# A change to a kernel

A Trainium2 kernel in raw Bass. Each change is traced through the code before it is run; then its result is given, and at the end why.

## The inputs

From the reference program:

~~~python
kernel_name = 'mk_hybrid_d1_jaxref_r8_3c020f'
~~~

The reference program's inputs, by name, type and shape:

~~~text
L0_attn_a_hidden_states: float32 [4, 512, 128]
L0_attn_a_rms1_w: float32 [128]
L0_attn_a_rms2_w: float32 [128]
L0_attn_a_in_proj_w: float32 [128, 512]
L0_attn_a_conv_w: float32 [256, 1, 4]
L0_attn_a_conv_b: float32 [256]
L0_attn_a_x_proj_w: float32 [256, 96]
L0_attn_a_dt_proj_w: float32 [64, 256]
L0_attn_a_dt_proj_b: float32 [256]
L0_attn_a_A_log: float32 [256, 16]
L0_attn_a_D_skip: float32 [256]
L0_attn_a_out_proj_w: float32 [256, 128]
L0_attn_a_router_w: float32 [128, 8]
L0_attn_a_Wg: float32 [8, 128, 512]
L0_attn_a_Wu: float32 [8, 128, 512]
L0_attn_a_Wd: float32 [8, 512, 128]
L0_attn_b_W_dq: float32 [64, 128]
L0_attn_b_W_uq: float32 [128, 64]
L0_attn_b_W_dkv: float32 [64, 128]
L0_attn_b_W_uk: float32 [128, 64]
L0_attn_b_W_uv: float32 [128, 64]
L0_attn_b_W_o: float32 [128, 128]
L0_ffn_w_gate: int32 [384, 128]
L0_ffn_w_up: int32 [384, 128]
L0_ffn_w_down: int32 [128, 384]
~~~

## The kernel

This version passes the check below. Parts that the changes do not touch are left out, as marked.

~~~python
from contextlib import ExitStack
import concourse.bass as bass
from concourse import mybir
F32 = mybir.dt.float32
BF16 = mybir.dt.bfloat16
F32R = mybir.dt.float32r
I32 = mybir.dt.int32
U32 = mybir.dt.uint32
ALU = mybir.AluOpType
ACT = mybir.ActivationFunctionType
AX = mybir.AxisListType.X
P = 128
EPS = 1e-5
NEG = -1.0e38
class Chain:
    def __init__(self, eng, sem):
        self.eng, self.sem, self.n = eng, sem, 0
    def link(self, ins):
        self.n += 1
        ins.then_inc(self.sem, 1)
        self.eng.wait_ge(self.sem, self.n)
def build(nc, x_in, rms1_w, rms2_w, in_proj_w, conv_w, conv_b, x_proj_w, dt_proj_w, dt_proj_b,
          A_log, D_skip, out_proj_w, router_w, Wg, Wu, Wd, W_dq, W_uq, W_dkv, W_uk, W_uv, W_o,
          w_gate, w_up, w_down, out):
    NB, L, D = x_in.shape
    NT = NB * L // P
    TB = L // P
    DI = in_proj_w.shape[1] // 2
    CT = DI // P
    NS = A_log.shape[1]
    DC = conv_w.shape[2]
    RK = dt_proj_w.shape[0]
    NE, _, FF = Wg.shape
    FT = FF // P
    HID = w_gate.shape[0]
    HT = HID // P
    QL, KVL = W_dq.shape[0], W_dkv.shape[0]
    NH, HS = 16, D // 16
    HG = 4
    HB = 2
    HL = HB * L
    QS = float(HS) ** -0.5
    DQ = 1.0 / 127.0
# ... lines 44 to 47 left out
    with ctx:
        def sb(name, shape, dt=F32):
            return ctx.enter_context(nc.sbuf_tensor(name, shape, dt))
        def sem(name):
            return ctx.enter_context(nc.semaphore(name))
        ps = ctx.enter_context(nc.psum_tensor("ps", [P, 8, 512], F32))
        def bank(k, n=1):
            return ps[:, k, :] if n == 1 else ps[:, k:k + n, :]
        x = sb("x", [P, NT, D])
        r = sb("r", [P, NT, D])
        NROW = D + 2
# ... lines 59 to 81 left out
        LATE = 16 * L
        SPARE = 32
        HIDDEN_AT = 32 * 1024 - SPARE
        LATE_AT = HIDDEN_AT + 2 * HT * L
        ARENA = LATE_AT + LATE
# ... lines 87 to 122 left out
        bc3 = carve([HL], BF16)
# ... lines 124 to 130 left out
        RING, STATES, SUMS, BS = 3, 3, 4, 3
# ... lines 132 to 139 left out
        bs = carve([BS, L])
        cp = carve([L])
        dBx = carve([RING, CT, L])
        TH = NT // 2
        NBLK = TH * 2 + NE - 1
        YR = 4
        CH = (0, 3, 8, 13, 18, NBLK)
# ... lines 147 to 164 left out
        dts = carve([HB, L])
        at[0] = ARENA - 3 * NE * FF
        wgu = carve([NE, 2, FF])
# ... lines 168 to 178 left out
        QR = 7 * HS
        MR = QR + 3
        SL = 3
# ... lines 182 to 220 left out
        wst = carve([2, 2, FF])
        gt = carve([2, TB, 2, D])
        assert at[0] <= 11 * 1024 - SPARE + 2 * (2 * (NH // 2) * L) // 2
        xg = (xg0, xg1)
        gtl = ot[:, :, :].rearrange("p u l -> p (u l)").rearrange("p (b j k d) -> p b j k d", b=2, j=TB, k=2)
        got = (gt[:, 0], gt[:, 1], gtl[:, 0], gtl[:, 1])
        NTOK = HB * L
        moe_rows = [nc.dram_tensor(f"moe_rows{h}", [NBLK * P, NROW], F32).ap() for h in range(2)]
        moe_out = [nc.dram_tensor(f"moe_out{h}", [2 * (NTOK + NBLK * P), D], F32).ap() for h in range(2)]
        def kslot(b):
            return (SL - 1 - b) % SL
        s_x = [sem(f"x_loaded{b}") for b in range(NB)]
        s_w = sem("mamba_weights_loaded")
        s_aw = sem("attn_ffn_weights_loaded")
        s_out = sem("out_stored")
        s_dch = sem("dve_chain")
        s_ach = sem("act_chain")
        s_pch = sem("pool_chain")
        s_const = sem("constants_ready")
# ... lines 240 to 251 left out
        s_cv = sem("conv_done")
        s_cd = sem("conv_on_dve_done")
        s_cc = sem("conv_on_dve_step")
        s_xc = sem("xc_ready")
        s_pj = sem("x_proj_done")
        s_dts = sem("dt_ready")
        s_bc3 = sem("bc_split_ready")
        s_dtp = sem("dt_proj_done")
        s_v = sem("softplus_input_ready")
        s_aexp = sem("exp_A_ready")
        s_ones = [sem(f"ones_placed{b}") for b in range(SL)]
        s_vpad = sem("value_padding_ready")
        s_rows = sem("one_and_zero_rows_ready")
        s_kz = sem("key_rows_cleared")
        s_rs = sem("reciprocal_sum_ready")
        s_u = sem("softplus_log_ready")
        s_dl = sem("delta_ready")
        s_dx = sem("dx_ready")
        s_bps = sem("b_broadcast_done")
        s_cps = sem("c_broadcast_done")
        s_bs = sem("b_copied")
        s_da = sem("dA_ready")
        s_dbx = sem("dBx_ready")
        s_scan = sem("scan_done")
        s_hc = sem("hC_ready")
        s_cp = sem("c_copied")
        s_hp = sem("hC_on_pool_ready")
        s_ys = sem("y_summed")
        s_yg = sem("y_gated")
        s_op = sem("out_proj_done")
# ... lines 282 to 289 left out
        s_wu = sem("up_weights_loaded")
        s_wd = sem("down_weights_loaded")
        s_wg = sem("gate_weights_loaded")
# ... lines 293 to 348 left out
        def wait(eng, s, n):
            if not isinstance(n, int) or n > 0:
                eng.wait_ge(s, n)
        def tiles(b):
            return slice(TB * b, TB * b + TB)
        max_rows = bank(7).bitcast(BF16)[0:6 * (NH // 4), 0:L]
        def ffn_input(p, b):
            return (xT[:, 0, :], xT[:, 1, :], xE[:, 0:L], xT[:, 0, :])[b] if p else h2T[:, b, :]
        def o_bank(b, qt):
            return 6 if b == NB - 1 and qt % 2 else 7
        def tiles_of(h):
            return slice(2 * TB * h, 2 * TB * h + 2 * TB)
        def state_of(b, n):
            return b * NS + n
        ON_POOL, POOL_LAG, SUM_LAG = ((1, 3, 6, 8, 11, 13), (1, 3, 6, 8, 11, 13), (5, 10), (1, 3, 6, 8, 11, 13)), 2, 2
        NST = NB * NS
# ... lines 365 to 372 left out
        def pool_count(g):
            return len([p for p in on_pool if p <= g])
        def dve_count(g):
            return len([d for d in on_dve if d <= g])
        def mamba_in(h, c):
            return h2T[:, HB + c, :] if h else xT[:, c, :]
# ... lines 379 to 387 left out
        def turn(rows, cols=P):
            turn.n += 1
            k = [turn.n - 1 - g.start for g in PREPS if g.start < turn.n <= g.stop][0]
            return ps[0:rows, 7, k * P:k * P + cols]
        turn.n = 0
        PREPS = [slice(0, 4), slice(4, 8), slice(8, 11), slice(11, 14), slice(14, 15), slice(15, 17)]
        prep = []
        for src, dst in ((0, wgT), (1, wuT), (2, None)):
# ... lines 396 to 408 left out
        NPREP = len(prep)
        turns = (((0, 0, 0), (0, 2, P)), ((1, 0, 0), (1, 2, P)), ((0, 1, 0), (1, 1, 2 * P)), ((0, 3, 0),), ((1, 3, 0),))
        TURNS = len(turns)
        PAIRS, UNITS, LAG = NH // 2, (NH // 4) * TB, 2
        HP = PAIRS // 2
        uses = {"qk": "qk_rest", "o_turn": "o_add"}
        PATTERN = (("maxima", 0, "use", "maxima", 1, "maxima", "values", "short"),
# ... lines 416 to 420 left out
        steps, later, use = [], [], []
# ... lines 422 to 479 left out
        NITEM = len(items)
        before = [("o_turn", last, 0), ("o_turn", last, 1)] + later
# ... lines 482 to 486 left out
        def item(*what):
            return items.index(what)
        def tile_number(p, b, f):
            return (p * NB + b - 2) * HT + f
        assert PREPS[-1].stop == NPREP
        def attend(parts, events):
            for name, *args in events:
                if name in parts:
                    parts[name](*args)
        @block.sync
        def _(sp):
            for b in range(NB):
                sp.dma_start(x[:, tiles(b), :], xd[b]).then_inc(s_x[b], 16)
            sp.wait_ge(s_w, 16 * len(loads))
            for dst, src in (
                (wint[:, 0, :].rearrange("p (t d) -> p t d", t=HT), w_gate.rearrange("(t p) d -> p t d", p=P)),
# ... lines 503 to 505 left out
                (auk[:, 0:KVL], W_uk), (auv[:, 0:KVL], W_uv), (ao[:, :], W_o),
            ):
                sp.dma_start(dst, src).then_inc(s_aw, 16)
            sp.dma_start(wde[:, :, :].rearrange("p e (t d) -> p e t d", t=FT),
                         Wd.rearrange("e (t p) d -> p e t d", p=P)).then_inc(s_wd, 16)
            sp.wait_ge(s_zr, 1)
            for h in range(2):
                sp.dma_start(moe_rows[h].rearrange("(p q) d -> p q d", p=P),
                             blank).then_inc(s_zf, 16)
            sp.wait_ge(s_cv, NB)
            sp.wait_ge(s_cd, NB)
            sp.wait_ge(s_dtp, CT * NB)
            sp.dma_start(wgu[:, :, 0, :], Wg.rearrange("e p f -> p e f")).then_inc(s_wg, 16)
            sp.dma_start(wgu[:, :, 1, :], Wu.rearrange("e p f -> p e f")).then_inc(s_wu, 16)
            def load_blocks(h):
                sp.wait_ge(s_op, NB)
                sp.wait_ge(s_sc[h], 16 * 2 * TH)
                for q in range(len(CH) - 1):
                    sp.dma_start(xg[h][:, CH[q]:CH[q + 1], :],
                                 moe_rows[h][CH[q] * P:CH[q + 1] * P, :].rearrange("(b p) d -> p b d", p=P)
                                 ).then_inc(s_xg[h][q], 16)
            def load_outputs(b):
                h, c = divmod(b, HB)
                for k in range(YR):
                    sp.wait_ge(s_yst[k], 16 * len([i for i in range(NBLK * (h + 1)) if i % YR == k]))
                sp.dma_start(got[b], moe_out[h][2 * c * L:2 * (c + 1) * L, :].rearrange(
                    "(j p k) d -> p j k d", p=P, k=2)).then_inc(s_ga[b], 16)
            load_blocks(0)
            load_blocks(1)
            def place_ones(b):
                sp.wait_ge(s_rows, 1)
                sp.wait_ge(s_kz, b + 1)
                for r in range(2):
                    sp.dma_start(kz[64 * r + QR:64 * r + MR, kslot(b), r, :, :],
                                 onesr[0:3, :].unsqueeze(1).to_broadcast([3, PAIRS, L])).then_inc(s_ones[b], 16)
            def place_zeros(b):
                if b == 2:
                    sp.wait_ge(s_fu, tile_number(0, NB - 1, HT - 1) + 1)
                for r in range(2):
                    sp.dma_start(qq[64 * r + QR:64 * r + 64, b % SL, :, :],
                                 zeror[0:64 - QR, :].unsqueeze(1).to_broadcast([64 - QR, PAIRS, L])
                                 ).then_inc(s_qz[b], 16)
            def place(b, w, parts):
                g = kslot(b) if w else b % SL
                for n, part in enumerate(((0, 0, 1, 0, 2, 1, 1), (0, 1, 0, 2, 0, 1, 2))[w]):
                    if part in parts:
                        for r in range(2):
                            rows = slice(64 * r + HS * n, 64 * r + HS * n + HS)
                            sp.dma_start(kz[rows, g, r, :, :] if w else qq[rows, g, :, :],
                                         qp[64 * r:64 * r + 64, w, part, :]).then_inc(s_qk[b][w], 16)
            def place_first(b, w):
                if b >= SL:
                    sp.wait_ge(s_s2, 2 * UNITS * (b - SL + 1))
                if w == 0 and b:
                    if b < SL:
                        place_ones(b)
                    place_zeros(b)
                sp.wait_ge(s_qh, 2 * b + w + 1)
                place(b, w, (0,))
            def place_rest(b, w):
                sp.wait_ge(s_qp, 2 * (2 * b + w) + 2)
                place(b, w, (1, 2))
# ... lines 568 to 582 left out
        def _(pool):
            G = nc.gpsimd
# ... lines 585 to 620 left out
            def powers(col, width):
                asked[0] += 1
                pool.wait_ge(s_var, asked[0])
                G.tensor_tensor(small[:, 2, col:col + width], small[:, 1, col:col + width],
                                neghalf[:, col:col + width], ALU.pow).then_inc(s_rstd, 1)
            for h in range(HB):
                powers(2 * TB * h, 2 * TB)
                powers(2 * TB * h, 2 * TB)
            pool.wait_ge(s_aw, 16 * 9)
            G.tensor_copy(wflt[:, :, :], wint[:, :, :]).then_inc(s_wflt, 1)
            def scatter(h, t, k):
                pool.wait_ge(s_sl, h + 1)
                pool.wait_ge(s_zf, 32)
                G.indirect_dma_start(moe_rows[h], bass.IndirectOffsetOnAxis(ap=slotu[:, h, k, t:t + 1], axis=0),
                                     nbr[:, t // TB, t % TB, :], None).then_inc(s_sc[h], 16)
            def put_block(i):
                h, k = divmod(i, NBLK)
                pool.wait_ge(s_yb, i + 1)
                pool.wait_ge(s_dst, h + 1)
                G.indirect_dma_start(moe_out[h], bass.IndirectOffsetOnAxis(ap=target[:, h, k:k + 1], axis=0),
                                     yb[:, i % YR, :], None).then_inc(s_yst[i % YR], 16)
            for h in range(HB):
                pool.wait_ge(s_dl, HB * h + 1)
                G.tensor_tensor(dx[:, :, 0:L], delta[:, :, 0:L], xc[:, :, 0:L], ALU.mult).then_inc(s_dx, 1)
                for c in range(HB):
                    cs = slice(c * L, c * L + L)
                    pool.wait_ge(s_dx, HB * h + c + 1)
                    for n in range(NS):
                        g = state_of(HB * h + c, n)
                        pool.wait_ge(s_bs, g + 1)
                        if g < RING:
                            pool.wait_ge(s_zf, 32)
                        wait(pool, s_scan, CT * (g - RING + 1))
                        G.tensor_tensor(dBx[:, g % RING, :, :], dx[:, :, cs],
                                        bs[:, g % BS, :].unsqueeze(1).to_broadcast([P, CT, L]),
                                        ALU.mult).then_inc(s_dbx, 1)
                        if c == 0 and n == NS - 4:
                            pool.wait_ge(s_dl, HB * h + HB)
                            G.tensor_tensor(dx[:, :, L:HL], delta[:, :, L:HL], xc[:, :, L:HL], ALU.mult).then_inc(s_dx, 1)
                        p = g - POOL_LAG
                        if p in on_pool:
                            m = pool_count(p)
                            pool.wait_ge(s_cp, m)
                            pool.wait_ge(s_scan, CT * p + CT)
                            k = sums.index(p)
                            wait(pool, s_ys, k - SUMS + 1)
                            G.tensor_tensor(hC[:, k % SUMS, :, :], hst[:, p % STATES, :, :],
                                            cp[:, :].unsqueeze(1).to_broadcast([P, CT, L]),
# ... lines 669 to 673 left out
            def clear_keys(b):
                G.memset(kz[:, kslot(b), :, :, :].rearrange("p r j l -> p (r j l)").bitcast(F32), 0.0).then_inc(s_kz, 1)
            def clear_values(b):
                v1 = vv[:, b].rearrange("p t h w -> p (t h) w")
                ch.link(G.memset(v1, 0.0))
                G.memset(v1[:, :, HS:HS + 1], 1.0).then_inc(s_vpad, 1)
            pool.wait_ge(s_op, NB)
            G.memset(onesr[:, :], 1.0)
            G.memset(zeror[:, :], 0.0).then_inc(s_rows, 1)
            def norm(b):
                powers(TB * b, TB)
            def add_output(b, qt):
                pool.wait_ge(s_yn, b * TB + qt + 1)
                G.tensor_tensor(x[:, TB * b + qt, :], x[:, TB * b + qt, :], yn[:, qt, :], ALU.add).then_inc(s_ya, 1)
            def split_qk(b, w):
                n = 2 * b + w
                pool.wait_ge(s_qr, n + 1)
                if b:
                    pool.wait_ge(s_qk[b - 1][w], 16 * 14)
                G.tensor_copy(qp[:, w, 1, :], qr[:, w, :]).then_inc(s_qp, 1)
                pool.wait_ge(s_qp, 2 * n + 1)
                G.tensor_tensor(qp[:, w, 2, :], qr[:, w, :], qp[:, w, 1, :], ALU.subtract).then_inc(s_qp, 1)
            def split_max(b, q):
                k, n = b % 2, 2 * b + q
                pool.wait_ge(s_mx, (2 * b + q + 1) * HP * TURNS)
                wait(pool, s_mt, n - 3)
                js = slice(HP * q, HP * q + HP)
                src, rest = nm[:, k, :, :, js], nr[:, k, :, :, js]
                first, second, third = (m3[:, k, q, :, :, c, :] for c in range(3))
                ch.link(G.tensor_copy(first, src))
                ch.link(G.tensor_tensor(rest, src, first, ALU.subtract))
                ch.link(G.tensor_copy(second, rest))
                G.tensor_tensor(third, rest, second, ALU.subtract).then_inc(s_m3, 1)
# ... lines 707 to 731 left out
        def _(act):
            S = nc.scalar
# ... lines 734 to 739 left out
            def mamba_input(h, c, k):
                act.wait_ge(s_tr, HB * h + c + 1)
                S.activation(mamba_in(h, c), bank(k), ACT.Copy, scale=w1c[:, 0:1]).then_inc(s_xT, 1)
            for c in range(HB):
                mamba_input(0, c, c)
            def moe_input(b):
                act.wait_ge(s_tr2, b + 1)
                S.activation(h2T[:, b, :], bank((4, 5, 7, 7)[b]), ACT.Copy, scale=w2c[:, 0:1]).then_inc(s_h2T, 1)
            def logits(h):
                act.wait_ge(s_rt, h + 1)
                S.copy(wtok[:, tiles_of(h), :],
                       ps[:, 7 * h, 0:2 * TB * NE].rearrange("p (t e) -> p t e", e=NE)).then_inc(s_rx, 1)
            def router_exp(h):
                act.wait_ge(s_rs2, h + 1)
                S.activation(wtok[:, tiles_of(h), :], wtok[:, tiles_of(h), :], ACT.Exp).then_inc(s_re, 1)
            for h in range(HB):
                if h:
                    act.wait_ge(s_op, HB * h)
                for c in range(HB):
                    b = HB * h + c
                    banks = ((2, 3, 4, 5), (6, 7, 0, 1))[c]
                    for e in range(CT):
                        act.wait_ge(s_ip, 4 * b + e + 1)
                        S.copy(xip[:, c, e, 4:4 + L], bank(banks[e])).then_inc(s_xi, 1)
                    for e in range(CT):
                        act.wait_ge(s_ip, 4 * b + 2 + e + 1)
# ... lines 766 to 775 left out
                            moe_input(1)
                        else:
                            for k in range(HB):
                                mamba_input(1, k, 4 + k)
                if h:
                    logits(h - 1)
                for c in range(HB):
                    b = HB * h + c
                    act.wait_ge(s_pj, b + 1)
                    S.copy(dts[0:RK, c, :], ps[0:RK, (4, 0)[c], :]).then_inc(s_dts, 1)
                S.preload_act_table_set("natural_log_exp_and_others")
                if h:
                    router_exp(h - 1)
                for c in range(HB):
                    b = HB * h + c
                    act.wait_ge(s_v, b + 1)
                    ch.link(S.activation(u[:, c, :, :], u[:, c, :, :], ACT.Exp))
                    S.activation(u[:, c, :, :], u[:, c, :, :], ACT.Ln, bias=1.0).then_inc(s_u, 1)
                def copy_b(g):
                    act.wait_ge(s_bps, g + 1)
                    wait(act, s_dbx, g - BS + 1)
                    S.copy(bs[:, g % BS, :], bank(4 + g % 2)).then_inc(s_bs, 1)
                def copy_c(g):
                    act.wait_ge(s_cps, g + 1)
                    wait(act, s_hp, pool_count(g) - 1)
                    S.copy(cp[:, :], bank(2 + g % 2)).then_inc(s_cp, 1)
                def decay(g, n, c, e):
                    wait(act, s_scan, CT * (g - 1) + e + 1)
                    S.activation(bank(6 + e), delta[:, e, c * L:c * L + L], ACT.Exp,
                                 scale=aneg[:, e, n:n + 1]).then_inc(s_da, 1)
                first = state_of(HB * h, 0)
                copy_b(first)
                copy_b(first + 1)
                for c in range(HB):
                    act.wait_ge(s_dl, HB * h + c + 1)
                    for n in range(NS):
                        g = state_of(HB * h + c, n)
                        decay(g, n, c, 0)
                        if g + 2 < first + HB * NS:
                            copy_b(g + 2)
                        decay(g, n, c, 1)
                        if g in on_pool:
                            copy_c(g)
            def prep_copies(q):
                act.wait_ge(s_wp, PREPS[q].stop)
                for n, (src, _, _, _, dst, _) in list(enumerate(prep))[PREPS[q]]:
                    if n in (NPREP - 2, NPREP - 6):
                        S.activation(dst.rearrange("p (r d j) -> p j r d", r=2, d=HS),
                                     src.rearrange("p (j r d) -> p j r d", r=2, d=HS), ACT.Copy,
                                     scale=QS if n == NPREP - 2 else 1.0).then_inc(s_wpc, 1)
                    else:
                        S.copy(dst, src).then_inc(s_wpc, 1)
            S.preload_act_table(ACT.Silu)
            def turn(b):
                act.wait_ge(s_at, b + 1)
                wait(act, s_av, b)
                S.copy(xA[:, 0:L], bank(7)).then_inc(s_axT, 1)
            def first_part(b, w):
                act.wait_ge(s_aq, 2 * b + w + 1)
                if b:
                    act.wait_ge(s_qk[b - 1][w], 16 * 14)
                S.copy(qp[:, w, 0, :], bank(7)).then_inc(s_qh, 1)
            def vals(b):
                act.wait_ge(s_av, b + 1)
                act.wait_ge(s_vpad, b + 1)
                S.copy(vv[:, b, :, :, 0:HS], bank(7).rearrange("p (t h d) -> p t h d", t=TB, d=HS)).then_inc(s_vv, 1)
            def place_max(b, q):
                n = 2 * b + q
                act.wait_ge(s_mt, n + 1)
                if b:
                    act.wait_ge(s_mp[b - 1][q], 32)
                S.copy(mrow[0:6 * HP, q, :], max_rows).then_inc(s_mr, 1)
                act.wait_ge(s_mr, n + 1)
                for r in range(2):
                    act.dma_start(qq[64 * r + QR:64 * r + MR, b % SL, HP * q:HP * q + HP, :],
                                  mrow[3 * HP * r:3 * HP * (r + 1), q, :]).then_inc(s_mp[b][q], 16)
            def exps(c, q):
                kt = c % TB
                if q == 0:
                    wait(act, s_pv, c - 1)
                act.wait_ge(s_s2, 2 * c + q + 1)
                S.activation(pt[:, c % 2, 2 * q:2 * q + 2, kt * P:L], ps[:, 2 * q:2 * q + 2, kt * P:L],
                             ACT.Exp).then_inc(s_ex, 1)
            def outputs(c):
                if c % TB == TB - 1:
                    b, n = c // UNITS, c // TB
                    act.wait_ge(s_pv, c + 1)
                    wait(act, s_ott, b * TB)
                    S.copy(ot[:, n % 4, :], bank(6)).then_inc(s_ot, 1)
            def f_turn(p, b):
                act.wait_ge(s_ft, p * NB + b + 1)
                S.copy(ffn_input(p, b), bank(7)).then_inc(s_fxT, 1)
            parts = dict(f_turn=f_turn, turn=turn, qk=first_part, vals=vals, place_max=place_max, scores=exps, values=outputs,
                         h2turn=lambda c: moe_input(HB + c), route=lambda: logits(1), top_a=lambda: router_exp(1), prep=prep_copies)
            def tile_silu(n):
                act.wait_ge(s_fg, n + 1)
                wait(act, s_fh, n - 1)
                S.activation(fsg[:, n % 2, :], bank(n % 2), ACT.Silu, scale=DQ).then_inc(s_fs, 1)
            def ramp_tile(b, f):
                tile_silu(tile_number(0, b, f))
                if (b, f) == (NB - 1, HT - 1):
                    S.preload_act_table(ACT.Exp)
            parts["tile"] = ramp_tile
            def block_input(i):
                act.wait_ge(s_xt, i + 1)
                if i > 1:
                    act.wait_ge(s_u2, item("block", i - 2) + 1)
                S.activation(xh[:, i % 2, :], ps[:, 5, 0:P], ACT.Copy,
                             scale=w2c[:, 0:1]).then_inc(s_xh, 1)
            def block_weights(i):
                h, k = divmod(i, NBLK)
                if k == 0:
                    act.wait_ge(s_eb, h + 1)
                expert = S.value_load(ebt[0:1, h, k:k + 1], min_val=0, max_val=NE - 1)
                if i == 0:
                    act.wait_ge(s_op, NB)
                    act.wait_ge(s_wg, 16)
                    act.wait_ge(s_wu, 16)
                if i > 1:
                    act.wait_ge(s_u2, item("block", i - 2) + 1)
                S.copy(wst[:, i % 2, :, :].rearrange("p g f -> p (g f)"),
                       wgu[:, bass.ds(expert, 1), :, :].rearrange("p o g f -> p (o g f)")).then_inc(s_ws, 1)
            block_weights(0)
            block_input(0)
            block_weights(1)
            block_input(1)
            for m, what in enumerate(items):
# ... lines 903 to 919 left out
        def _(dve):
            V = nc.vector
            ch = Chain(dve, s_dch)
            count = {"var": 0}
            def moments(src, b, n=TB):
                t0 = TB * b
                for j in range(n):
                    last = V.bn_stats(stats[:, t0 + j, :], src[:, t0 + j, :])
                ch.link(last)
                for j in range(n):
                    last = V.bn_aggr(mv[:, t0 + j, :], stats[:, t0 + j, :])
                ch.link(last)
            def power(n):
                count["var"] += 1
                n.then_inc(s_var, 1)
                dve.wait_ge(s_rstd, count["var"])
            def normalise(dst, src, t, rcol):
                return V.tensor_scalar(dst, src, mv[:, t, 0:1], rcol, ALU.subtract, ALU.mult)
            for c in range(HB):
# ... lines 939 to 976 left out
            def top_a(h):
                sl = tiles_of(h)
                dve.wait_ge(s_rx, h + 1)
                ch.link(V.tensor_reduce(m8[:, sl], wtok[:, sl, :], AX, ALU.max))
                V.tensor_tensor(wtok[:, sl, :], wtok[:, sl, :], m8[:, sl].unsqueeze(2).to_broadcast([P, TH, NE]),
                                ALU.subtract).then_inc(s_rs2, 1)
# ... lines 983 to 1023 left out
            def rank_bank(h):
                return ps[:, (1, 7)[h], 0:(TH + 1) * NE].rearrange("p (t e) -> p t e", e=NE)
            input_norm(1)
            for h in range(HB):
                for c in range(HB):
# ... lines 1029 to 1032 left out
                    for k in range(1, DC):
                        dve.wait_ge(s_cc, (DC - 1) * b + k)
                        V.scalar_tensor_tensor(acc, xip[:, c, 1, 1 + k:1 + k + L], convw[:, 1, k:k + 1], acc,
                                               ALU.mult, ALU.add).then_inc(s_cd if k == DC - 1 else s_cc, 1)
                if h:
                    top_a(h - 1)
                for c in range(HB):
                    b = HB * h + c
                    cs = slice(c * L, c * L + L)
                    rows = slice(RK, RK + 2 * NS)
                    src = ps[rows, (4, 0)[c], :]
                    dve.wait_ge(s_pj, b + 1)
                    ch.link(V.tensor_copy(bcp[rows, c, 0, :], src))
                    ch.link(V.tensor_tensor(bcr[rows, c, :], src, bcp[rows, c, 0, :], ALU.subtract))
                    V.tensor_copy(bc3[0:2 * NS, cs], bcp[rows, c, 0, :])
                    ch.link(V.tensor_copy(bcp[rows, c, 1, :], bcr[rows, c, :]))
                    V.tensor_copy(bc3[2 * NS:4 * NS, cs], bcp[rows, c, 1, :])
                    V.tensor_tensor(bc3[rows, cs], bcr[rows, c, :], bcp[rows, c, 1, :],
                                    ALU.subtract).then_inc(s_bc3, 1)
                for c in range(HB):
                    b = HB * h + c
                    for e in range(CT):
                        dve.wait_ge(s_dtp, 2 * b + e + 1)
                        last = V.tensor_scalar(v[:, c, e, :], bank((2, 6)[c] + e), dtb[:, e:e + 1], None, ALU.add)
                    ch.link(last)
# ... lines 1058 to 1068 left out
                def scan(g, e):
                    dve.wait_ge(s_da, CT * g + e + 1)
                    if e == 0:
                        dve.wait_ge(s_dbx, g + 1)
                        if g >= STATES:
                            if g - STATES in on_pool:
                                dve.wait_ge(s_hp, pool_count(g - STATES))
                            else:
                                dve.wait_ge(s_hc, dve_count(g - STATES))
                    V.tensor_tensor_scan(hst[:, g % STATES, e, :], bank(6 + e), dBx[:, g % RING, e, :], 0.0,
                                         ALU.mult, ALU.add).then_inc(s_scan, 1)
                def weigh(g):
                    if g in on_pool:
                        return
                    k = sums.index(g)
                    dve.wait_ge(s_cps, g + 1)
                    dve.wait_ge(s_scan, CT * g + CT)
                    wait(dve, s_ys, k - SUMS + 1)
                    V.tensor_tensor(hC[:, k % SUMS, :, :], hst[:, g % STATES, :, :],
                                    bank(2 + g % 2).unsqueeze(1).to_broadcast([P, CT, L]), ALU.mult).then_inc(s_hc, 1)
                def gate(c):
                    dve.wait_ge(s_ys, state_of(HB * h + c, NS))
                    cs = slice(c * L, c * L + L)
                    V.tensor_tensor(zs[:, :, cs], bank(0, 2), zs[:, :, cs], ALU.mult).then_inc(s_yg, 1)
# ... lines 1093 to 1115 left out
                def h2_norm(h, asked):
                    dve.wait_ge(s_rstd, asked)
                    if h:
                        dve.wait_ge(s_sc[0], 16 * 2 * TH)
                    for c in range(HB):
                        for j in range(TB):
                            t = TB * (HB * h + c) + j
                            last = V.tensor_scalar(nb[:, c, j, :], r[:, t, :], small[:, 2, t:t + 1], None, ALU.mult)
                        last.then_inc(s_h2, 1)
# ... lines 1125 to 1127 left out
            def targets(h):
                for q in range(len(CH) - 1):
                    dve.wait_ge(s_xg[h][q], 16)
                ch.link(V.tensor_tensor(second, xg[h][:, :, D + 1], ebk[:, h, :], ALU.not_equal))
                V.tensor_tensor(target[:, h, :], second, xg[h][:, :, D], ALU.add).then_inc(s_dst, 1)
            def add_r(b):
                V.tensor_tensor(x[:, tiles(b), :], x[:, tiles(b), :], r[:, tiles(b), :], ALU.add).then_inc(s_xr, 1)
# ... lines 1135 to 1149 left out
            def layernorm_start(b):
                sl = slice(TB * b, TB * b + TB)
                moments(x, b)
                count["var"] += 1
                V.tensor_scalar(small[:, 1, sl], mv[:, sl, 1], EPS, None, ALU.add).then_inc(s_var, 1)
            def layernorm_end(b, k, done):
                dve.wait_ge(s_rstd, count["var"])
                for j in range(TB):
                    t = TB * b + j
                    last = normalise(nb[:, k, j, :], x[:, t, :], t, small[:, 2, t:t + 1])
                last.then_inc(done, 1)
            turned = [(s_sc[1], 16 * 2 * TH)]
            def norm(b):
                dve.wait_ge(s_fa, b + 1)
                layernorm_start(b)
            def f_norm(p, b):
                if p:
                    dve.wait_ge(s_ya, TB * (b + 1))
                layernorm_start(b)
            def normalise_block(b):
                dve.wait_ge(*turned[0])
                layernorm_end(b, b % 2, s_an)
                turned[0] = (s_at, b + 1)
            def f_normalise(p, b):
                dve.wait_ge(*turned[0])
                layernorm_end(b, b % 2, s_fn)
                turned[0] = (s_ft, p * NB + b + 1)
            def rest_part(b, w):
                dve.wait_ge(s_qh, 2 * b + w + 1)
                wait(dve, s_qp, 2 * (2 * b + w - 2) + 2)
                V.tensor_tensor(qr[:, w, :], bank(7), qp[:, w, 0, :], ALU.subtract).then_inc(s_qr, 1)
# ... lines 1181 to 1193 left out
            def finish(b, qt):
                n = b * TB + qt + 1
                dve.wait_ge(s_ott, n)
                o = bank(o_bank(b, qt)).rearrange("p (h w) -> p h w", w=32)
                V.reciprocal(rs[:, qt, :], o[:, :, HS]).then_inc(s_rs, 1)
                dve.wait_ge(s_rs, n)
                wait(dve, s_ya, n - TB)
                V.tensor_tensor(yn[:, qt, :].rearrange("p (h d) -> p h d", d=HS), o[:, :, 0:HS],
                                rs[:, qt, :].unsqueeze(2).to_broadcast([P, NH, HS]), ALU.mult).then_inc(s_yn, 1)
# ... lines 1203 to 1206 left out
            def block_out(i):
                dve.wait_ge(s_dn, i + 1)
                wait(dve, s_yst[i % YR], 16 * (i // YR))
                V.tensor_copy(yb[:, i % YR, :], ps[:, 6, 0:D]).then_inc(s_yb, 1)
            def hid(p, b, f):
                n = tile_number(p, b, f)
                dve.wait_ge(s_fs, n + 1)
                dve.wait_ge(s_fu, n + 1)
                if f == 0:
                    wait(dve, s_fd, p * NB + b - 1)
                V.tensor_tensor(fhh[:, b % 2, f, :], fsg[:, n % 2, :], bank(2 + n % 2), ALU.mult).then_inc(s_fh, 1)
            def down_bank(p, b):
                return 4 + b % 2 if p else (7, 7, 6, 6)[b]
            def add(p, b):
                q = p * NB + b
                dve.wait_ge(s_fd, q + 1)
                V.scalar_tensor_tensor(x[:, tiles(b), :], bank(down_bank(p, b)).rearrange("p (j d) -> p j d", j=TB),
                                       DQ * DQ, x[:, tiles(b), :], ALU.mult, ALU.add).then_inc(s_fa, 1)
# ... lines 1225 to 1250 left out
        def _(pe):
            T = nc.tensor
            def mm(o, l, rr, start=True, stop=True):
                return T.matmul(o, l, rr, start=start, stop=stop)
            pe.wait_ge(s_const, 2)
            def turn_input(h, c, k):
                pe.wait_ge(s_nb, HB * h + c + 1)
                for j in range(TB):
                    last = T.transpose(ps[:, k, j * P:j * P + P], nb[:, c, j, :], ident[:])
                last.then_inc(s_tr, 1)
            for c in range(HB):
                turn_input(0, c, c)
            def prepare(q):
                pe.wait_ge(s_wflt, 1)
                pe.wait_ge(s_aw, 16 * 9)
                wait(pe, s_wpc, PREPS[q].start)
                pe.wait_ge(s_sl, 2)
                for o, l, rr, turned, _, _ in prep[PREPS[q]]:
                    (T.transpose(o, l, rr) if turned else mm(o, l, rr)).then_inc(s_wp, 1)
            def turn_h2(b):
                pe.wait_ge(s_h2, b + 1)
                for j in range(TB):
                    last = T.transpose(ps[:, (4, 5, 7, 7)[b], j * P:j * P + P], nb[:, b % HB, j, :], ident[:])
                last.then_inc(s_tr2, 1)
            def router(h):
                pe.wait_ge(s_h2T, HB * h + HB)
                for c in range(HB):
                    for j in range(TB):
                        t = c * TB + j
                        last = mm(ps[:, 7 * h, t * NE:t * NE + NE], h2T[:, HB * h + c, j * P:j * P + P], rw[:])
                last.then_inc(s_rt, 1)
            def rank(h):
                pe.wait_ge(s_mk, h + 1)
                o = ps[:, (1, 7)[h], 0:(TH + 1) * NE]
                m = mk[:, :, :].rearrange("p t e -> p (t e)")
                mm(o, tri[:, :], m, stop=False)
                for t in range(1, TH + 1):
                    last = mm(o[:, t * NE:], onesq[:, :], m[:, 0:(TH + 1 - t) * NE], start=False, stop=(t == TH))
                last.then_inc(s_rk, 1)
            pe.wait_ge(s_w, 16 * len(loads))
            pe.wait_ge(s_dconst, 1)
            for h in range(HB):
# ... lines 1293 to 1295 left out
                for c in range(HB):
                    banks = ((2, 3, 4, 5), (6, 7, 0, 1))[c]
                    for m in range(4):
                        mm(bank(banks[m]), ipw[:, m * P:m * P + P], mamba_in(h, c)).then_inc(s_ip, 1)
                for c in range(HB):
                    b = HB * h + c
                    pe.wait_ge(s_xi, 2 * b + 2)
                    for k in range(DC):
                        last = mm(bank((2, 6)[c]), convd[:, k, :], xip[:, c, 0, 1 + k:1 + k + L],
                                  start=(k == 0), stop=(k == DC - 1))
                    last.then_inc(s_cv, 1)
                    if c == 0:
                        pe.wait_ge(s_zs, 2 * b + 2)
# ... lines 1309 to 1319 left out
                for c in range(HB):
# ... lines 1321 to 1325 left out
                    for e in range(CT):
                        last = mm(ps[0:RK + 2 * NS, (4, 0)[c], :], xpw[:, e, :], xc[:, e, c * L:c * L + L],
                                  start=(e == 0), stop=(e == CT - 1))
                    last.then_inc(s_pj, 1)
                for c in range(HB):
                    b = HB * h + c
                    pe.wait_ge(s_dts, b + 1)
                    for e in range(CT):
                        mm(bank((2, 6)[c] + e), dtw[0:RK, e * P:e * P + P], dts[0:RK, c, :]).then_inc(s_dtp, 1)
                pe.wait_ge(s_v, HB * h + HB)
                pe.wait_ge(s_bc3, HB * h + HB)
                def row(n):
                    return sel[0:96, n, :]
                def spread_b(g):
                    n, c = g % NS, g // NS % HB
                    wait(pe, s_bs, g - 1)
                    mm(bank(4 + g % 2), row(n), bc3[0:96, c * L:c * L + L]).then_inc(s_bps, 1)
                def spread_c(g):
                    n, c = g % NS, g // NS % HB
                    if g - 2 in on_pool:
                        pe.wait_ge(s_cp, pool_count(g - 2))
                    else:
                        wait(pe, s_hc, dve_count(g - 2))
                    mm(bank(2 + g % 2), row(n + NS), bc3[0:96, c * L:c * L + L]).then_inc(s_cps, 1)
                def skip(c):
                    for e in range(CT):
                        mm(bank(e), dskd[:, e, :], xc[:, e, c * L:c * L + L], stop=False)
                def ysum(g):
                    if g in on_pool:
                        pe.wait_ge(s_hp, pool_count(g))
                    else:
                        pe.wait_ge(s_hc, dve_count(g))
                    src = hC[:, sums.index(g) % SUMS, :, :]
                    for e in range(CT):
                        last = mm(bank(e), ident[:], src[:, e, :], start=False, stop=(g % NS == NS - 1))
                    last.then_inc(s_ys, 1)
                def sum_up(g):
                    if g - SUM_LAG in on_pool:
                        ysum(g - SUM_LAG)
                    if g in on_dve:
                        ysum(g)
                first, end = state_of(HB * h, 0), state_of(HB * h + HB, 0)
                spread_b(first)
                spread_c(first)
                if h:
                    rank(h - 1)
                spread_b(first + 1)
                spread_c(first + 1)
                spread_b(first + 2)
                wait(pe, s_sl, h)
                skip(0)
                for g in range(first, end):
                    if g + 3 < end:
                        spread_b(g + 3)
                    if g > first:
                        if (g - 1) % NS == 0 and g - 1 > first:
                            pe.wait_ge(s_yg, 2 * h + 1)
                            skip(1)
                        sum_up(g - 1)
                    if first < g < end - 1:
                        spread_c(g + 1)
                sum_up(end - 1)
                pe.wait_ge(s_yg, 2 * h + 2)
# ... lines 1389 to 1394 left out
            def turn_last(c):
                pe.wait_ge(s_r, NB)
                wait(pe, s_h2T, HB + c)
                turn_h2(HB + c)
            def rank_last():
                pe.wait_ge(s_rx, HB)
                rank(HB - 1)
            def block_turn(i):
                h, k = divmod(i, NBLK)
                for q in range(len(CH) - 1):
                    if k == CH[q]:
                        pe.wait_ge(s_xg[h][q], 16)
                wait(pe, s_xh, i)
                T.transpose(ps[:, 5, 0:P], xg[h][:, k, 0:D], ident[:]).then_inc(s_xt, 1)
            def gate_up(i):
                pe.wait_ge(s_ws, i + 1)
# ... lines 1411 to 1422 left out
            def down(i, e):
                pe.wait_ge(s_hm, item("block", i) + 1)
                wait(pe, s_yb, i)
                for f in range(FT):
                    last = mm(ps[:, 6, 0:D], hs[:, i % 2, f * P:f * P + P],
                              wde[:, bass.ds(e, 1), f * D:f * D + D].rearrange("p o d -> p (o d)"),
                              start=(f == 0), stop=(f == FT - 1))
                last.then_inc(s_dn, 1)
            bank7_read = [[(s_wpc, NPREP)]]
            def bank7(reader, count):
                for s, n in bank7_read[0]:
                    pe.wait_ge(s, n)
                bank7_read[0] = list(zip(reader, count))
            def turn(b):
                pe.wait_ge(s_an, b + 1)
                bank7((s_axT,), (b + 1,))
                for j in range(TB):
                    last = T.transpose(ps[:, 7, j * P:j * P + P], nb[:, b % 2, j, :], ident[:])
                last.then_inc(s_at, 1)
            def qk(b, w):
                bank7((s_qh, s_qr), (2 * b + w + 1,) * 2)
                pe.wait_ge(s_axT, b + 1)
                mm(bank(7), (wqq, mT)[w][:], xA[:, 0:L]).then_inc(s_aq, 1)
            def vals(b):
                bank7((s_vv,), (b + 1,))
                for j in range(TB):
                    last = mm(ps[:, 7, j * P:j * P + P], xA[:, j * P:j * P + P], vx[:])
                last.then_inc(s_av, 1)
# ... lines 1451 to 1464 left out
            def place_max(b, q):
                n = 2 * b + q
                pe.wait_ge(s_m3, n + 1)
                bank7((s_mr,), (n + 1,))
                for qt in range(TB):
                    last = T.transpose(max_rows[:, qt * P:qt * P + P],
                                       m3[:, b % 2, q, qt, :, :, :].rearrange("p r c j -> p (r c j)"), identb[:])
                last.then_inc(s_mt, 1)
# ... lines 1473 to 1485 left out
            def values(c):
                b, u, kt = c // UNITS, c // TB % 4, c % TB
                pe.wait_ge(s_ex, 2 * c + 2)
                if c == 0:
                    pe.wait_ge(s_fa, NB)
                if kt == 0:
                    wait(pe, s_ot, c // TB)
                for g in range(4):
                    last = mm(ps[32 * g:32 * g + 32, 6, kt * P:L], vv[:, b, kt, 4 * u + g, :],
                              pt[:, c % 2, g, kt * P:L], start=(kt == 0), stop=(kt == TB - 1))
                last.then_inc(s_pv, 1)
            def finish(b, qt):
                pe.wait_ge(s_ot, 4 * (b + 1))
                if o_bank(b, qt) == 7:
                    bank7((s_yn,), (b * TB + qt + 1,))
                elif qt > 1:
                    pe.wait_ge(s_yn, b * TB + qt - 1)
                for u in range(4):
                    last = T.transpose(ps[:, o_bank(b, qt), u * P:u * P + P], ot[:, u, qt * P:qt * P + P], ident[:])
                last.then_inc(s_ott, 1)
            def f_turn(p, b):
                pe.wait_ge(s_fn, p * NB + b + 1)
                bank7((s_fxT,), (p * NB + b + 1,))
                for j in range(TB):
                    last = T.transpose(ps[:, 7, j * P:j * P + P], nb[:, b % 2, j, :], ident[:])
                last.then_inc(s_ft, 1)
            parts = dict(f_turn=f_turn, turn=turn, qk=qk, vals=vals, maxima=maxima, place_max=place_max, scores=scores,
                         values=values, o_turn=finish, h2turn=turn_last, route=lambda: router(1), rank=rank_last, prep=prepare)
            pe.wait_ge(s_wd, 16)
            pe.wait_ge(s_bs, 2 * CT * NS)
            block_turn(0)
            block_turn(1)
            def moe_tile(b, f):
                m = item("tile", b, f)
                pe.wait_ge(s_fxT, b + 1)
                wait(pe, s_sg, m - 1)
                mm(bank(m % 2), wgT[:, f * P:f * P + P], ffn_input(0, b)).then_inc(s_g, 1)
                wait(pe, s_hm, m - 1)
                mm(bank(2 + m % 2), wuT[:, f * P:f * P + P], ffn_input(0, b)).then_inc(s_u2, 1)
            def ffn_tile(p, b, f):
                n = tile_number(p, b, f)
                pe.wait_ge(s_fxT, p * NB + b + 1)
                wait(pe, s_fh, n - 1)
                mm(bank(n % 2), wgT[:, f * P:f * P + P], ffn_input(p, b)).then_inc(s_fg, 1)
                mm(bank(2 + n % 2), wuT[:, f * P:f * P + P], ffn_input(p, b)).then_inc(s_fu, 1)
            def ffn_down(p, b):
                q = p * NB + b
# ... lines 1533 to 1575 left out
_INS = ["hidden_states", "rms1_w", "rms2_w", "in_proj_w", "conv_w", "conv_b", "x_proj_w", "dt_proj_w",
        "dt_proj_b", "A_log", "D_skip", "out_proj_w", "router_w", "Wg", "Wu", "Wd"]
_INS = ["L0_attn_a_" + n for n in _INS] + ["L0_attn_b_" + n for n in
                                           ("W_dq", "W_uq", "W_dkv", "W_uk", "W_uv", "W_o")]
_INS += ["L0_ffn_" + n for n in ("w_gate", "w_up", "w_down")]
_SHAPE = (4, 512, 128)
def kernel(**inputs):
# ... lines 1583 to 1588 left out
    for name in _INS:
        a = _np.ascontiguousarray(inputs[name])
        arrays[f"in_{name}"] = a
        args.append(nc.dram_tensor(f"in_{name}", a.shape, _mybir.dt.from_np(a.dtype), kind="ExternalInput").ap())
    out = nc.dram_tensor("out_0", _SHAPE, _mybir.dt.float32, kind="ExternalOutput").ap()
# ... lines 1594 to 1597 left out
~~~

## The check

Each version is built for the chip and then run in the instruction-level simulator with its race detector on. The run must end, and the outputs must be finite and agree with the reference within bounds. A version can fail by a data race, a semaphore race, a deadlock, NaN or inf, wrong values, a read of memory that it has not written, or a refusal by the build. The simulator fills memory that was never written with NaN and refuses most reads of bytes that still belong to an earlier tile.

## Change 1, to the kernel above

~~~diff
--- before.py
+++ after.py
@@ -227,6 +227,7 @@
         NTOK = HB * L
         moe_rows = [nc.dram_tensor(f"moe_rows{h}", [NBLK * P, NROW], F32).ap() for h in range(2)]
         moe_out = [nc.dram_tensor(f"moe_out{h}", [2 * (NTOK + NBLK * P), D], F32).ap() for h in range(2)]
+        b_rows = nc.dram_tensor("b_rows", [NB, NS, L], F32).ap()
         def kslot(b):
             return (SL - 1 - b) % SL
         s_x = [sem(f"x_loaded{b}") for b in range(NB)]
@@ -267,9 +268,9 @@
         s_u = sem("softplus_log_ready")
         s_dl = sem("delta_ready")
         s_dx = sem("dx_ready")
-        s_bps = sem("b_broadcast_done")
+        s_bt = sem("b_rows_stored")
         s_cps = sem("c_broadcast_done")
-        s_bs = sem("b_copied")
+        s_bs = [sem(f"b_row_spread{k}") for k in range(BS)]
         s_da = sem("dA_ready")
         s_dbx = sem("dBx_ready")
         s_scan = sem("scan_done")
@@ -512,11 +513,29 @@
             for h in range(2):
                 sp.dma_start(moe_rows[h].rearrange("(p q) d -> p q d", p=P),
                              blank).then_inc(s_zf, 16)
-            sp.wait_ge(s_cv, NB)
-            sp.wait_ge(s_cd, NB)
-            sp.wait_ge(s_dtp, CT * NB)
-            sp.dma_start(wgu[:, :, 0, :], Wg.rearrange("e p f -> p e f")).then_inc(s_wg, 16)
-            sp.dma_start(wgu[:, :, 1, :], Wu.rearrange("e p f -> p e f")).then_inc(s_wu, 16)
+            def expert_weights(m):
+                if m == 0:
+                    sp.wait_ge(s_cv, NB)
+                    sp.wait_ge(s_cd, NB)
+                    sp.wait_ge(s_dtp, CT * NB)
+                    sp.wait_ge(s_bt, 16 * NB)
+                    sp.wait_ge(s_bc3, NB)
+                k, w = divmod(m, 2)
+                sp.dma_start(wgu[:, k, w, :], (Wg, Wu)[w][k]).then_inc((s_wg, s_wu)[w], 16)
+            for h in range(HB):
+                for b in range(HB * h, HB * h + HB):
+                    sp.wait_ge(s_dts, b + 1)
+                    sp.dma_start(b_rows[b], dts[RK:RK + NS, b % HB, :]).then_inc(s_bt, 16)
+                for b in range(HB * h, HB * h + HB):
+                    sp.wait_ge(s_bt, 16 * HB * (h + 1))
+                    for n in range(NS):
+                        g = state_of(b, n)
+                        wait(sp, s_dbx, g - BS + 1)
+                        sp.dma_start(bs[:, g % BS, :], b_rows[b, n:n + 1, :].to_broadcast([P, L])
+                                     ).then_inc(s_bs[g % BS], 16)
+                        m = g - NS * HB - 4
+                        if 0 <= m < 2 * NE:
+                            expert_weights(m)
             def load_blocks(h):
                 sp.wait_ge(s_op, NB)
                 sp.wait_ge(s_sc[h], 16 * 2 * TH)
@@ -647,7 +666,7 @@
                     pool.wait_ge(s_dx, HB * h + c + 1)
                     for n in range(NS):
                         g = state_of(HB * h + c, n)
-                        pool.wait_ge(s_bs, g + 1)
+                        pool.wait_ge(s_bs[g % BS], 16 * (g // BS + 1))
                         if g < RING:
                             pool.wait_ge(s_zf, 32)
                         wait(pool, s_scan, CT * (g - RING + 1))
@@ -782,7 +801,7 @@
                 for c in range(HB):
                     b = HB * h + c
                     act.wait_ge(s_pj, b + 1)
-                    S.copy(dts[0:RK, c, :], ps[0:RK, (4, 0)[c], :]).then_inc(s_dts, 1)
+                    S.copy(dts[0:RK + 2 * NS, c, :], ps[0:RK + 2 * NS, (4, 0)[c], :]).then_inc(s_dts, 1)
                 S.preload_act_table_set("natural_log_exp_and_others")
                 if h:
                     router_exp(h - 1)
@@ -791,10 +810,6 @@
                     act.wait_ge(s_v, b + 1)
                     ch.link(S.activation(u[:, c, :, :], u[:, c, :, :], ACT.Exp))
                     S.activation(u[:, c, :, :], u[:, c, :, :], ACT.Ln, bias=1.0).then_inc(s_u, 1)
-                def copy_b(g):
-                    act.wait_ge(s_bps, g + 1)
-                    wait(act, s_dbx, g - BS + 1)
-                    S.copy(bs[:, g % BS, :], bank(4 + g % 2)).then_inc(s_bs, 1)
                 def copy_c(g):
                     act.wait_ge(s_cps, g + 1)
                     wait(act, s_hp, pool_count(g) - 1)
@@ -803,16 +818,11 @@
                     wait(act, s_scan, CT * (g - 1) + e + 1)
                     S.activation(bank(6 + e), delta[:, e, c * L:c * L + L], ACT.Exp,
                                  scale=aneg[:, e, n:n + 1]).then_inc(s_da, 1)
-                first = state_of(HB * h, 0)
-                copy_b(first)
-                copy_b(first + 1)
                 for c in range(HB):
                     act.wait_ge(s_dl, HB * h + c + 1)
                     for n in range(NS):
                         g = state_of(HB * h + c, n)
                         decay(g, n, c, 0)
-                        if g + 2 < first + HB * NS:
-                            copy_b(g + 2)
                         decay(g, n, c, 1)
                         if g in on_pool:
                             copy_c(g)
@@ -889,8 +899,8 @@
                 expert = S.value_load(ebt[0:1, h, k:k + 1], min_val=0, max_val=NE - 1)
                 if i == 0:
                     act.wait_ge(s_op, NB)
-                    act.wait_ge(s_wg, 16)
-                    act.wait_ge(s_wu, 16)
+                    act.wait_ge(s_wg, 16 * NE)
+                    act.wait_ge(s_wu, 16 * NE)
                 if i > 1:
                     act.wait_ge(s_u2, item("block", i - 2) + 1)
                 S.copy(wst[:, i % 2, :, :].rearrange("p g f -> p (g f)"),
@@ -1040,8 +1050,8 @@
                     b = HB * h + c
                     cs = slice(c * L, c * L + L)
                     rows = slice(RK, RK + 2 * NS)
-                    src = ps[rows, (4, 0)[c], :]
-                    dve.wait_ge(s_pj, b + 1)
+                    src = dts[rows, c, :]
+                    dve.wait_ge(s_dts, b + 1)
                     ch.link(V.tensor_copy(bcp[rows, c, 0, :], src))
                     ch.link(V.tensor_tensor(bcr[rows, c, :], src, bcp[rows, c, 0, :], ALU.subtract))
                     V.tensor_copy(bc3[0:2 * NS, cs], bcp[rows, c, 0, :])
@@ -1336,10 +1346,6 @@
                 pe.wait_ge(s_bc3, HB * h + HB)
                 def row(n):
                     return sel[0:96, n, :]
-                def spread_b(g):
-                    n, c = g % NS, g // NS % HB
-                    wait(pe, s_bs, g - 1)
-                    mm(bank(4 + g % 2), row(n), bc3[0:96, c * L:c * L + L]).then_inc(s_bps, 1)
                 def spread_c(g):
                     n, c = g % NS, g // NS % HB
                     if g - 2 in on_pool:
@@ -1365,18 +1371,13 @@
                     if g in on_dve:
                         ysum(g)
                 first, end = state_of(HB * h, 0), state_of(HB * h + HB, 0)
-                spread_b(first)
                 spread_c(first)
                 if h:
                     rank(h - 1)
-                spread_b(first + 1)
                 spread_c(first + 1)
-                spread_b(first + 2)
                 wait(pe, s_sl, h)
                 skip(0)
                 for g in range(first, end):
-                    if g + 3 < end:
-                        spread_b(g + 3)
                     if g > first:
                         if (g - 1) % NS == 0 and g - 1 > first:
                             pe.wait_ge(s_yg, 2 * h + 1)
@@ -1512,7 +1513,6 @@
             parts = dict(f_turn=f_turn, turn=turn, qk=qk, vals=vals, maxima=maxima, place_max=place_max, scores=scores,
                          values=values, o_turn=finish, h2turn=turn_last, route=lambda: router(1), rank=rank_last, prep=prepare)
             pe.wait_ge(s_wd, 16)
-            pe.wait_ge(s_bs, 2 * CT * NS)
             block_turn(0)
             block_turn(1)
             def moe_tile(b, f):
~~~

### Trace

1. Hunks in order.
- New DRAM `b_rows [NB, NS, L]`.
- `s_bps` is dropped, `s_bt` is new, and `s_bs` becomes BS=3 semaphores.
- Sync queue: stores dts rows to `b_rows`, broadcasts them into `bs`, and loads `wgu` per expert inside that loop.
- Pool: waits on `s_bs[g % BS]`.
- ACT: copies RK+2·NS rows into `dts`; `copy_b` goes.
- ACT: `s_wg` and `s_wu` thresholds become 16·NE.
- DVE: the bc3 split reads `dts` instead of PSUM.
- PE: `spread_b` (banks 4 and 5) and the final `s_bs` wait go.

2. Sizes. `_SHAPE` gives NB=4, L=512, D=128. `sel[0:96]` with `bc3[2*NS:4*NS]` followed by `bc3[rows]` gives 6·NS=96, so NS=16 and RK=64. The old PE wait of 2·CT·NS equals NB·NS=64 with CT=2. The widened copy is partitions 0 to 95, start 0, from PSUM bank 4 or 0 to SBUF, which ACT may do. The x_proj matmul writes `ps[0:RK + 2*NS, ...]`, exactly those 96 rows, and `act.wait_ge(s_pj, b + 1)` precedes the copy. No unwritten row is read.

3. Which rows are B? The old `row(n)` selected B and `row(n + NS)` C, so B is rows RK..RK+NS. `dts[RK:RK + NS, b % HB, :]` is [16,512], matching `b_rows[b]`. The value is now plain fp32, no worse than a sum of three bf16 parts. `b_rows[b, n:n+1, :].to_broadcast([P, L])` is a repeated source with a dense 128-partition destination; the Trainium skill allows a source to repeat. It is a DRAM to SBUF copy with no cast, provided carve's default dtype is F32 (carve is left out); `dts` and `bs` share that default.

4. DRAM write before read. h=0: stores b=0 and 1 each add 16 to `s_bt`; then the wait is 16·2·1=32, the full sum of everything issued. The Trainium skill warns that two DMAs sharing a semaphore can meet a partial threshold early, but here only the total is waited for. h=1: the stores come after 32 was seen, and the wait is 64, again the total. Closed.

5. The `bs` ring. g=0,1,2 fill slots 0,1,2 with no dbx wait. g=3: `s_dbx` ≥ 1, so dBx(0) has read slot 0. Pool waits for g=0 at s_bs[0] ≥ 16, and for g=3 at ≥ 32. g=32: slot 2, DMA waits `s_dbx` ≥ 30, Pool waits 16·(10+1)=176; slot 2 holds g=2,5,...,32, eleven DMAs. g=63: slot 0, 16·22=352, twenty-two DMAs. A slot's next DMA is issued only after Pool has consumed the previous one, which implies its full count. One in flight per semaphore. Closed.

6. Can the Sync queue stall the others? Before the loop it issued the x loads, weights, `wde` and `s_zf`. h=0 needs `s_dts` 1 and 2, which ACT gives without Sync. g=3..31 need dbx of g-3, which needs slot g-3 already issued. Stores for h=1 wait `s_dts` 3 and 4, coming after `s_op` 2, which needs only g ≤ 31, all issued. `expert_weights(0)` is at g=36: cv, cd, dtp, bt and bc3 all finish before Pool could have given `s_dbx` 34, because the h=1 PE prologue waits `s_v` and `s_bc3` at 4. No cycle.

7. Expert loads. m = g-36 for 0 ≤ m < 2·NE. If NE=8, g runs 36..51, below 64. k, w = divmod(m, 2) covers every expert and both halves. NE copies per semaphore, waited for at 16·NE, the total. CH reaches past 18 to NBLK=16+NE-1, consistent with NE=8.

8. Does `wgu` overwrite live `dts`? It is placed by `at[0] = ARENA - 3 * NE * FF` right after `dts`, so overlap is plausible. New readers of `dts` are the DMA (s_bt ≥ 64 waited), DVE (s_bc3 ≥ 4 waited) and PE (s_dtp ≥ 8 waited). All three are in the m=0 branch, and later experts follow on the same queue. Closed.

9. Rewriting `dts` in h=1. ACT waits `s_op` 2 first. out_proj follows the ysums, which follow scan, dBx, `s_bs` and therefore `s_bt` 32; the DVE read precedes `s_bc3`, which PE waits for. Ordered.

10. DVE source. `dve.wait_ge(s_dts, b + 1)` covers the ACT write. The subtract reads `dts[rows]` and `bcp[rows]`, both starting at partition 64, the same quadrant, so the skill's two-input hang does not arise. One tensor moved from PSUM to SBUF; legal.

11. PSUM after the removals. Bank 4 and bank 0 now have ACT as sole reader of x_proj, and PE waits `s_dts` before dt_proj, so `skip(0)` into bank 0 is ordered. In h=1 the in_proj of c=0 rewrites banks 4 and 5; their old `copy_b` readers no longer exist. `block_turn(0)` writes bank 5: the removed `s_bs` wait protected it only from `copy_b`. Its `s_xg` wait also descends from `s_op` 4.

12. ACT without `copy_b`. `decay` keeps `s_dl` and `s_scan`; `copy_c` keeps `s_cps` and `s_hp`. bc3 in h=1 is rewritten by DVE after h=0's `spread_c`, which precedes `s_op` 2.

13. Is `bs` written too early now? Formerly the first write followed `s_v` and `s_bc3`; now it may come right after `s_dts` 2 and the store. u and v stay live up to `s_dl`, later than the old `copy_b(first)`, so they did not share bytes with `bs`. The `blank` source: old `copy_b` had no `s_zf` wait; now the `bs` DMA has none either, though dBx has one. Conv scratch is finished before x_proj. The remaining candidates are `bcp` and `bcr`, which DVE writes and reads until `s_bc3`; their placement is in left-out lines, so an overlap with `bs` can be neither shown nor excluded.

14. Is `dts` held longer than its neighbours permit? Its bytes must now survive until `s_bt` and `s_bc3`. v is written while PE may still read dts for the other chunk (c=0 v needs only dtp of b), so the c=0 part of v did not share the other chunk's bytes; the rest of v depends on its placement, which is left out.

15. Weighing: every printed ordering closes. The riskiest new access is the broadcast DMA into `bs`, closed by `wait(sp, s_dbx, g - BS + 1)` and the per-slot `s_bs` counts; the added `s_bt` and `s_bc3` waits before `wgu` cover the overlap that the longer life of `dts` creates. What remains is an unseen overlap of `bs` with the split scratch, or of v or dx with `dts`; either would be a data race. The forecast is a pass.

Verdict before the run: it passes the check (chance of passing: 75 in 100).

### Result

The version passed the check. It also gave the right result on a Trainium2 chip.

## Why change 1 passed

A near version failed with a data race:

~~~text
PsumBankConflict: PSUM bank conflict (core 0): Activation READ(ps) and the earlier DVE READ(ps) both use PSUM bank 4, partitions 64-95, and nothing orders them: the earlier instruction is DVE instruction #94 and engine Activation is only synchronized with DVE instructions through #93.
Prior Instruction I-3639 : DVE TensorCopy wait:S[x_proj_done]>=1 out=[dt.bfloat16@arena_set+5671968:[[88000, 32], [1, 512]]] in=[dt.float32@ps_set+264192:[[4096, 32], [1, 512]]]  update:S[dve_chain]++1
Current Instruction I-1412 : ACT TensorCopy wait:S[x_proj_done]>=1 out=[dt.float32@arena_set+33776:[[44000, 80], [1, 512]]] in=[dt.float32@ps_set+2048:[[4096, 80], [1, 512]]]  update:S[dt_ready]++1
~~~

From that version to this one:

~~~diff
--- before.py
+++ after.py
@@ -520,4 +520,5 @@
                     sp.wait_ge(s_dtp, CT * NB)
                     sp.wait_ge(s_bt, 16 * NB)
+                    sp.wait_ge(s_bc3, NB)
                 k, w = divmod(m, 2)
                 sp.dma_start(wgu[:, k, w, :], (Wg, Wu)[w][k]).then_inc((s_wg, s_wu)[w], 16)
@@ -801,5 +802,5 @@
                     b = HB * h + c
                     act.wait_ge(s_pj, b + 1)
-                    S.copy(dts[0:RK + NS, c, :], ps[0:RK + NS, (4, 0)[c], :]).then_inc(s_dts, 1)
+                    S.copy(dts[0:RK + 2 * NS, c, :], ps[0:RK + 2 * NS, (4, 0)[c], :]).then_inc(s_dts, 1)
                 S.preload_act_table_set("natural_log_exp_and_others")
                 if h:
@@ -1050,6 +1051,6 @@
                     cs = slice(c * L, c * L + L)
                     rows = slice(RK, RK + 2 * NS)
-                    src = ps[rows, (4, 0)[c], :]
-                    dve.wait_ge(s_pj, b + 1)
+                    src = dts[rows, c, :]
+                    dve.wait_ge(s_dts, b + 1)
                     ch.link(V.tensor_copy(bcp[rows, c, 0, :], src))
                     ch.link(V.tensor_tensor(bcr[rows, c, :], src, bcp[rows, c, 0, :], ALU.subtract))
~~~

The fragile place is x_proj's result in `ps`, bank 4 for c=0. In the kernel before the change, ACT copied `ps[0:RK, ...]`, partitions 0-63, while DVE read `ps[rows, ...]`, partitions 64-95. Both waited only on `s_pj`; the different quadrants kept them apart.

The near version widened ACT's read to `RK + NS`, the 80 partitions in the message, so ACT entered quadrant 64-95. DVE still read `ps[rows, (4, 0)[c], :]` there. Both instructions in the message wait for `x_proj_done` at 1, and nothing orders one against the other. The message shows the checker applying the rule to two reads. The PSUM page gives the same rule for the chip: ScalarE read against VectorE read in one bank and quadrant collides, and colliding readers mostly get wrong data.

In this version `src = dts[rows, c, :]` with `dve.wait_ge(s_dts, b + 1)` takes DVE out of the bank. ACT's copy of `RK + 2 * NS` = 96 rows puts the C rows in `dts` as well, so DVE reads only written bytes. One engine reads x_proj from PSUM, and the split follows that copy.

The trace in hindsight. The forecast was right. Step 11 decided it: "ACT as sole reader of x_proj"; steps 2 and 10 supply the written rows and the wait.

Step 6 gives a false reason: "because the h=1 PE prologue waits `s_v` and `s_bc3` at 4". `s_dbx` 34 means dBx of g=33, which needs `s_dl` 3, its `bs` slot and the scan of g=30, none of them behind that prologue. DVE's own order (the bc3 loop, then the v loop for both chunks) puts cv, cd, dtp and bc3 first, if the increments of `s_dl`, which are in left-out lines, follow both loops, and Sync's own wait for `s_bt` ahead of the h=1 `bs` loads puts bt first; the conclusion stands, as the run ended.

Step 7 words NE=8 as an assumption, but `NE, _, FF = Wg.shape` and the input list, with `L0_attn_a_Wg` as [8, 128, 512], give it. Step 8 lists PE among the new readers of `dts`, but dt_proj already read `dts[0:RK, c, :]` before the change; only the store DMA and DVE are new. Steps 13 and 14 rested on placements in left-out lines; the pass settles their doubts for the simulator, and the chip gave the right result.

To carry over. When a PSUM read by one engine is widened in partitions, check whether it enters a 32-partition quadrant of the same bank that another engine reads without an order between them. If the second reader moves to the SBUF copy, check that the copy covers all its rows and that it waits for the copy.
